# A change to a kernel

A Trainium2 kernel in raw Bass. Each change is traced through the code before it is run; then its result is given, and at the end why.

## The inputs

From the reference program:

~~~python
kernel_name = 'mk_audio_tower_d2_tok_audfeat512_r4_019aff'
~~~

The reference program's inputs, by name, type and shape:

~~~text
x: float32 [32, 500, 64]
L0_tok_weight: float32 [128, 192]
L0_tok_bias: float32 [1, 128]
L0_attn_theta_log: float32 [256]
L0_attn_nu_log: float32 [256]
L0_attn_gamma_log: float32 [256]
L0_attn_B_re: float32 [256, 128]
L0_attn_B_im: float32 [256, 128]
L0_attn_C_re: float32 [128, 256]
L0_attn_C_im: float32 [128, 256]
L0_attn_D: float32 [128, 128]
L0_ffn_gate_weight: float32 [16, 128]
L0_ffn_w1: float32 [16, 512, 128]
L0_ffn_w2: float32 [16, 128, 512]
L1_attn_Wq: float32 [128, 128]
L1_attn_Wk: float32 [128, 128]
L1_attn_Wv: float32 [128, 128]
L1_attn_Wo: float32 [128, 128]
L1_attn_idx_sample: int32 [38]
L1_ffn_w1: float32 [64, 128, 256]
L1_ffn_b1: float32 [64, 256]
L1_ffn_w2: float32 [64, 256, 128]
L1_ffn_b2: float32 [64, 128]
L1_ffn_router_w: float32 [128, 64]
L1_ffn_router_b: float32 [64]
~~~

## The kernel

This version passes the check below. Parts that the changes do not touch are left out, as marked.

~~~python
from contextlib import ExitStack
import concourse.bass as bass
from concourse import mybir
ALU = mybir.AluOpType
ACT = mybir.ActivationFunctionType
X = mybir.AxisListType.X
F32 = mybir.dt.float32
F16 = mybir.dt.float16
BF16 = mybir.dt.bfloat16
I32 = mybir.dt.int32
U32 = mybir.dt.uint32
B, L, D = 32, 166, 128
T = B * L
HALF = L // 2
NT = 2 * B
CH = 2 * L
NC = T // CH
# ... lines 18 to 21 left out
E0, FF0 = 16, 512
FC = FF0 // 128
E1, FF1, TOP1 = 64, 256, 42
HC = FF1 // 128
# ... lines 26 to 29 left out
GE, NG = 16, 4
TW, CW = 128, 384
NTW, NCW = 42, 14
TP = NTW * TW
# ... lines 34 to 36 left out
ST = 384
NST = (2 * T + E0 * (ST - 1)) // ST
SHARE = 1.0 / 64
# ... lines 40 to 42 left out
WARM = 8
# ... lines 44 to 51 left out
def chunk(c):
    return bass.ts(c, CH)
class Kernel:
# ... lines 55 to 63 stand in the diff
GC = GB * LC
TIMES = LC + STEP - 1
TABLE_ANGLE = 60
class RecurrenceTables:
    def __init__(self, nc, k, ctx):
        def sb(name, shape, dt=F32):
            return ctx.enter_context(nc.sbuf_tensor(f"lru_{name}", shape, dt))
# ... lines 71 to 101 left out
        self.done = k.semaphore("lru_tables_ready")
# ... lines 103 to 117 left out
        shape = [128, 2 * STEP, 128]
# ... lines 119 to 203 left out
        for m, turn in enumerate((ang[:, 2], ang[:, 1])):
# ... lines 205 to 223 left out
def constants_and_tokens(nc, k, x, w_tok, bias, tables):
    with ExitStack() as ctx:
# ... lines 226 to 235 left out
        made = k.semaphore("const_made")
        MADE = 8
        block = ctx.enter_context(nc.Block())
        @block.sync
        def _(sp):
            tables.sync_parameters(sp)
            sp.dma_start(wt[:], w_tok).then_inc(w_in, 16)
            sp.dma_start(bs[:], bias).then_inc(w_in, 16)
            for p in range(parts):
                cols = slice(p * per * CH, (p + 1) * per * CH)
                sp.dma_start(xs[:, :, cols], x[:, :, cols]).then_inc(x_in[p], 16)
                if p == 1:
                    tables.sync_weights(sp)
# ... lines 249 to 291 left out
        def _(dve):
            tables.dve_tables(dve, made, MADE)
        @block.scalar
        def _(act):
            act.wait_ge(w_in, 32)
            for c in range(NC):
                act.wait_ge(prod, c + 1)
                nc.scalar.activation(k.h[:, c * CH:(c + 1) * CH], k.bank[:, c % 4, 0:CH], ACT.Identity,
                                     bias=bs[:]).then_inc(h_ready, 1)
                if c == NC // 2:
# ... lines 302 to 308 stand in the diff
        st = ctx.enter_context(nc.sbuf_tensor(f"{name}_st", [tile, 4, tiles], F32))
# ... lines 310 to 313 left out
        root = k.semaphore(f"{name}_root")
# ... lines 315 to 327 stand in the diff
            looped = (count // DEEP - ahead) * DEEP
            with eng.Fori(0, looped // DEEP) as i:
# ... lines 330 to 334 left out
        def _(pe):
            pe.sem_inc(var, DEEP)
            def means(c, j):
                pe.wait_ge(centred, c + 1)
                nc.tensor.matmul(k.bank[:, j, 0:width], k.mean_w[:], k.h[:, span(c)], start=True, stop=True).then_inc(mean, 1)
# ... lines 340 to 371 left out
        def _(act):
            load_table(nc, k, table, ACT.Sqrt)
            def square(c, j):
                act.wait_ge(centred, c + DEEP + 1)
                act.wait_ge(var, c + 1)
                nc.scalar.activation(sq[:, j, :], k.hc[:, span(c)], ACT.Square).then_inc(squared, 1)
            chunks(act, square, 0)
            act.wait_ge(step, 1)
            nc.scalar.activation(st[:, 1], st[:, 0], ACT.Sqrt).then_inc(root, 1)
def recurrence(nc, k, tables):
    a = k.a
    with ExitStack() as ctx:
        def sb(name, shape, dt=F32):
            return ctx.enter_context(nc.sbuf_tensor(f"lru_{name}", shape, dt))
        def sem(name):
            return k.semaphore(f"lru_{name}")
# ... lines 388 to 391 left out
        UB = 3
        diag = sb("diag", [128, 2, 4, HALF])
        ut = sb("ut", [128, UB, STEP, GC])
# ... lines 395 to 402 left out
        wide = sb("wide", [128, 2, piece])
# ... lines 404 to 406 left out
        u_ready = sem("u_ready")
# ... lines 408 to 418 left out
        y_ready = sem("y_ready")
        y_added = sem("y_added")
        raw_in = [sem(f"w0_in{p}") for p in range(2)]
        w_high, w_wide = (sem(f"w0_{n}") for n in ("high", "wide"))
        zeros_made = sem("zeros_made")
        block = ctx.enter_context(nc.Block())
# ... lines 425 to 428 left out
        def _(sp):
            sp.wait_ge(zeros_made, 1)
            sp.dma_start(k.slots.rearrange("(p n) d -> p n d", p=128),
                         zeros[:].unsqueeze(1).broadcast_to([128, NST * ST // 128, 2 * 128])).then_inc(k.zeroed, 16)
            for p in range(NC):
                if p >= 2:
                    sp.wait_ge(w_wide, p - 1)
                sp.dma_start(wst[:, p % 2, :], a["w1"][:, p * piece:(p + 1) * piece]).then_inc(raw_in[p % 2], 16)
            sp.dma_start(k.w0_down, a["w2"].rearrange("p e f d -> p (e f d)")).then_inc(k.w2_in, 16)
# ... lines 438 to 476 left out
            def normed(c):
                g, at = c // PERG, c % PERG * 2
                if g >= UB:
                    dve.wait_ge(y_ready, STEP * (g - UB + 1))
                dve.wait_ge(spread, c + 1)
                whole = L // STEP * STEP
                out = ut[:, g % UB].rearrange("p i (b s) -> p b s i", b=GB)[:, at:at + 2]
                x = k.hc[:, chunk(c)].rearrange("p (b l) -> p b l", b=2)
                r = k.bank[:, c % 2, 0:CH].rearrange("p (b l) -> p b l", b=2)
                v.tensor_tensor(out[:, :, 0:L // STEP], x[:, :, 0:whole].rearrange("p b (s i) -> p b s i", i=STEP),
                                r[:, :, 0:whole].rearrange("p b (s i) -> p b s i", i=STEP), ALU.mult)
                v.tensor_tensor(out[:, :, LC - 1, 0:L - whole], x[:, :, whole:], r[:, :, whole:], ALU.mult).then_inc(u_ready, 1)
# ... lines 489 to 630 left out
class Normed:
    def __init__(self, nc, k, ctx, name, width=CH, tile=HALF):
        self.nc, self.k = nc, k
        self.width, self.tile, self.tiles = width, tile, width // tile
        self.diag = ctx.enter_context(nc.sbuf_tensor(f"{name}_diag", [128, 2, self.tiles, tile], F32))
        self.ut = ctx.enter_context(nc.sbuf_tensor(f"{name}_ut", [128, 2, width], F32))
        self.diag_ready = k.semaphore(f"{name}_diag_ready")
        self.spread = k.semaphore(f"{name}_rstd_spread")
        self.u_ready = k.semaphore(f"{name}_u_ready")
    def pool_diagonal(self, pool, c, j):
        k, shape = self.k, [128, self.tiles, self.tile]
        pool.wait_ge(self.spread, c + 1)
        self.nc.gpsimd.tensor_tensor(
            self.diag[:, j], k.ident[:, 0:self.tile].unsqueeze(1).broadcast_to(shape),
            k.rstd[:, bass.ts(c, self.tiles)].unsqueeze(2).broadcast_to(shape), ALU.mult).then_inc(self.diag_ready, 1)
# ... lines 646 to 651 left out
    def dve_apply(self, dve, c, j):
        dve.wait_ge(self.spread, c + 3)
        self.nc.vector.tensor_tensor(self.ut[:, j, :], self.k.hc[:, bass.ts(c, self.width)], self.k.bank[:, j, 0:self.width],
                                     ALU.mult).then_inc(self.u_ready, 1)
def first_mixture(nc, k):
    a = k.a
    with ExitStack() as ctx:
        def sb(name, shape, dt=F32):
            return ctx.enter_context(nc.sbuf_tensor(f"m0_{name}", shape, dt))
        def sem(name):
            return k.semaphore(f"m0_{name}")
        BIG = float(1 << 20)
# ... lines 664 to 670 stand in the diff
        rows = sb("rows", [128, NTW, E0 + 8])
        left = sb("left", [128, NTW, E0 + 8])
# ... lines 673 to 677 left out
        before = sb("before", [128, 128], F16)
# ... lines 679 to 681 left out
        place = sb("place", [128, E0, NTW])
# ... lines 683 to 690 left out
        owner = sb("owner", [128, NST])
        owner_i = sb("owner_i", [1, NST], I32)
        owned = sb("owned", [NST, 2, E0])
# ... lines 694 to 703 stand in the diff
        first = sem("token_first")
# ... lines 705 to 723 left out
        y_ready = sem("y_ready")
        y_kept = sem("y_kept")
        out = sem("out_ready")
        added = sem("out_added")
        block = ctx.enter_context(nc.Block())
# ... lines 729 to 731 left out
        def span(c):
            return slice(c * CW, (c + 1) * CW)
# ... lines 734 to 738 left out
            return t.rearrange("p (a e) n -> p a (e n)", a=2)
# ... lines 740 to 752 stand in the diff
            g.memset(before[:], 1.0).then_inc(made, 1)
# ... lines 754 to 759 stand in the diff
            g.memset(going[:, :, 0:1], 0.0).then_inc(made, 1)
# ... lines 761 to 763 left out
            pool.wait_ge(second, NCW)
            pool.wait_ge(slots, 1)
            for n in range(NTW):
                rows_n = min(TW, T - n * TW)
# ... lines 768 to 773 stand in the diff
            sc.activation(gi[:, 0:128], k.ident[:], ACT.Copy).then_inc(gate_in, 1)
            sc.activation(scale[:], k.rstd[:, 0:NTW], ACT.Copy, scale=1.0 - SHARE).then_inc(scaled, 1)
            act.wait_ge(scaled, 1)
            for b in range(NCW):
                act.wait_ge(product, b + 1)
                for q in range(3):
                    n = 3 * b + q
                    last = sc.activation(u_tok[:, n, 0], token_banks(b)[:, q, 0:128], ACT.Identity, scale=scale[:, n:n + 1])
                last.then_inc(first, 1)
            act.wait_ge(s, 2)
# ... lines 784 to 790 stand in the diff
            for j in range(PARTS * NST):
# ... lines 792 to 794 left out
        def _(dve):
# ... lines 796 to 801 left out
            def wide(t):
# ... lines 803 to 838 left out
            count, whole, ends, start = few[:, 0], few[:, 1], few[:, 2], few[:, 3]
# ... lines 840 to 848 left out
            v.tensor_tensor(edge[:], place[:], absent[:], ALU.add).then_inc(s, 1)
# ... lines 850 to 853 left out
            link(v.tensor_reduce(spot[:, 1], place[:].rearrange("p e n -> p n e"), X, ALU.max))
            v.tensor_copy(slot[:], spot[:]).then_inc(slots, 1)
# ... lines 856 to 863 stand in the diff
            v.tensor_copy(owner_i[:], owner[0:1]).then_inc(owners, 1)
            v.tensor_scalar(count, upto[:, :, NTW - 1], 1.0, None, ALU.max)
            v.tensor_scalar(owned[:, 0], ends[0:NST], tile_no[0:NST, 0:1], None, ALU.is_gt)
            v.tensor_scalar(owned[:, 1], start[0:NST], tile_no[0:NST, 0:1], None, ALU.is_le).then_inc(s, 1)
            n[0] += 1
            dve.wait_ge(s, n[0])
# ... lines 870 to 877 stand in the diff
            dve.wait_ge(parts_turned, 1)
# ... lines 879 to 886 stand in the diff
        @block.tensor
        def _(pe):
# ... lines 889 to 940 left out
            last.then_inc(y_ready, 1)
            pe.wait_ge(y_kept, 1)
# ... lines 943 to 949 stand in the diff
            return ctx.enter_context(nc.sbuf_tensor(f"ch_{name}", shape, dt))
# ... lines 951 to 954 left out
        self.count = sb("count", [128, L])
# ... lines 956 to 961 left out
        self.kept = k.semaphore("ch_counts_kept")
# ... lines 963 to 1004 left out
def sparse_attention(nc, k):
    a = k.a
    with ExitStack() as ctx:
        def sb(name, shape, dt=F32):
            return ctx.enter_context(nc.sbuf_tensor(f"at_{name}", shape, dt))
        def sem(name):
            return k.semaphore(f"at_{name}")
# ... lines 1012 to 1023 left out
        small_in = sem("small_in")
        made = sem("made")
        step = sem("choose_step")
        step_pe = sem("choose_product")
        with ExitStack() as first:
            def sb1(name, shape, dt=F32):
                return first.enter_context(nc.sbuf_tensor(f"at_{name}", shape, dt))
# ... lines 1031 to 1036 stand in the diff
            pos = sb1("pos", [HALF, 3, NS])
            line = sb1("line", [HALF, 2])
            pick = sb1("pick", [HALF, 2, NS + 1])
            ksm = sb1("ksm", [128, 2, NH, NS + 1])
# ... lines 1041 to 1046 stand in the diff
            kt_copied = sem("kt_copied")
            tok_ready = sem("token_major_ready")
# ... lines 1049 to 1055 left out
            block = first.enter_context(nc.Block())
            def exists(c):
                return not isinstance(c, int) or 0 <= c < NC
# ... lines 1059 to 1070 left out
            @block.sync
            def _(sp):
                for q, name in enumerate(("wq", "wv", "wk")):
# ... lines 1074 to 1090 stand in the diff
                g.memset(hmt[:], 1.0).then_inc(made, 1)
# ... lines 1092 to 1100 left out
                g.affine_select(out=expand[:].rearrange("p b g (h u) -> p (b g h) u", h=HG),
                                in_=expand[:].rearrange("p b g (h u) -> p (b g h) u", h=HG),
                                compare_op=ALU.not_equal, fill=1.0, base=0,
# ... lines 1104 to 1109 stand in the diff
                        act.wait_ge(sc_ready, 4 * (c - 1))
                    nc.scalar.activation(qt[:, j], k.bank[:, 2, 0:CH], ACT.Copy).then_inc(q_copied, 1)
                    act.wait_ge(kt_ready, c + 1)
                    nc.scalar.activation(kt_all[:, chunk(c)], k.bank[:, 3, 0:CH], ACT.Copy).then_inc(kt_copied, 1)
                    if exists(c - 2):
                        act.wait_ge(ks_ready, 2 * (c - 1))
                    for q in range(4):
                        act.wait_ge(tok_ready, 4 * c + q + 1)
                        for m, dst in enumerate((q_all[:, bass.ds(4 * c + q, 1), :].rearrange("p a b -> p (a b)"),
                                                 v_all[:, bass.ds(4 * c + q, 1), :].rearrange("p a b -> p (a b)"),
# ... lines 1120 to 1125 stand in the diff
            @block.vector
            def _(dve):
# ... lines 1128 to 1132 left out
                    dve.wait_ge(step, n[0])
# ... lines 1134 to 1142 stand in the diff
                def work(c, j):
# ... lines 1144 to 1151 left out
                    if isinstance(c, int) and c == COUNT:
# ... lines 1153 to 1160 stand in the diff
                        dve.wait_ge(peaked, m + 1)
                        v.tensor_tensor(m_all[:, q % 2, bass.ds((2 * c + q // 2) * NH, NH)], peak[:, q % 2],
                                        sc[:, :, NS:NS + 1].rearrange("p a b -> p (a b)"), ALU.subtract).then_inc(measured, 1)
                        if isinstance(c, int) and TAKE <= c <= TAKE + NU // 8 and q == 1:
                            choice.dve_round(dve, c - TAKE == NU // 8)
                        if isinstance(c, int) and c == COUNT - 1 and q == 3:
# ... lines 1167 to 1172 stand in the diff
                link(v.tensor_scalar(pos[:, 1], pos[:, 0], 0.0, float(L), ALU.is_lt, ALU.mult))
# ... lines 1174 to 1187 left out
            @block.tensor
# ... lines 1189 to 1207 stand in the diff
                        pe.wait_ge(ks_masked, 2 * c)
# ... lines 1209 to 1241 left out
                        sampled_scores(c, j, q)
# ... lines 1243 to 1248 stand in the diff
                    token_major(0, 0, q)
# ... lines 1250 to 1257 left out
                pe.wait_ge(u_summed, NC)
                pe.wait_ge(q_copied, NC)
                t.matmul(k.bank[:, 2, 0:B], w_qk[:, 1], u_sum[:], start=True, stop=True).then_inc(step_pe, 1)
# ... lines 1261 to 1263 left out
def attend(nc, k, q_all, kt_all, v_all, v_mean, w_o, hmu, choice, expand, uline, urow, hmt):
    with ExitStack() as ctx:
        def sb(name, shape, dt=F32):
            return ctx.enter_context(nc.sbuf_tensor(f"att_{name}", shape, dt))
        def sem(name):
            return k.semaphore(f"att_{name}")
# ... lines 1270 to 1293 left out
        normed = sem("normed")
# ... lines 1295 to 1302 left out
        block = ctx.enter_context(nc.Block())
# ... lines 1304 to 1309 left out
        def exists(b):
            return not isinstance(b, int) or 0 <= b < B
# ... lines 1312 to 1434 left out
        def _(pe):
# ... lines 1436 to 1523 left out
            pe.wait_ge(choice.kept, 3)
# ... lines 1525 to 1528 left out
            for b in range(B, B + 3):
# ... lines 1530 to 1532 left out
                turn(b - 1, b - 1)
                scatter(b - 2, b - 2)
# ... lines 1535 to 1649 stand in the diff
        def sb(name, shape, dt=F32):
            return ctx.enter_context(nc.sbuf_tensor(f"m1_{name}", shape, dt))
        def sem(name):
            return k.semaphore(f"m1_{name}")
# ... lines 1654 to 1656 left out
        NP = NCW // 2
        TB = WB // TW
        PARTS_Y = ((0, 4), (4, TB))
        KEEP = 4
        TURN_AT = 5
        norm = Normed(nc, k, ctx, "m1", CW, TW)
        ut = norm.ut
# ... lines 1664 to 1667 left out
        u_first = sb("u_first", [128, TP], F16)
        u_second = sb("u_second", [128, TP], F16)
# ... lines 1670 to 1680 left out
        small_in = sem("small_in")
        filled = sem("filled")
        u_high = sem("u_high")
        u_low = sem("u_low")
# ... lines 1685 to 1696 left out
        acc_ready = sem("acc_ready")
# ... lines 1698 to 1700 left out
        second_of = [sem(f"hidden_second{c}") for c in range(HC)]
        passed_pool = sem("pool_passed")
        y_ready = [sem(f"y_ready{q}") for q in range(2)]
# ... lines 1704 to 1706 left out
        group_in = sem("group_in")
        stored = sem("result_stored")
        block = ctx.enter_context(nc.Block())
# ... lines 1710 to 1713 left out
        def span(c):
            return slice(c * CW, (c + 1) * CW)
# ... lines 1716 to 1720 left out
        def _(sp):
            for dst, src in ((router[:], a["router"]), (rb[:], a["router_b"].partition_broadcast(128)), (b1[:], a["e_b1"]),
                             (b2[:], a["e_b2"])):
                sp.dma_start(dst, src).then_inc(small_in, 16)
            def weights(grp):
# ... lines 1726 to 1732 stand in the diff
                sp.dma_start(out[:, cols], k.h[:, cols]).then_inc(stored, 16)
            for grp in range(1, NG):
# ... lines 1735 to 1739 left out
        def _(pool):
# ... lines 1741 to 1774 left out
            def u_highs(c):
                if c >= NCW:
                    return
                act.wait_ge(norm.u_ready, c + 1)
                sc.activation(u_first[:, span(c)], ut[:, c % 2], ACT.Copy, scale=1.0 - SHARE).then_inc(u_high, 1)
# ... lines 1780 to 1782 left out
            def biases(p):
                act.wait_ge(bias_ready, p + 1)
                sc.activation(two(acc[:, 2 * p * CW:2 * (p + 1) * CW]), k.bank[:, 6:8, 0:CW], ACT.Copy).then_inc(acc_ready, 1)
# ... lines 1786 to 1825 left out
        def _(dve):
# ... lines 1827 to 1848 left out
            for p in range(NP):
# ... lines 1850 to 1872 left out
# ... lines 1873 to 1882 stand in the diff
                x = it % KEEP
                dve.wait_ge(first_of[0], it + 1)
                v.tensor_tensor(two(h0[:, x, 1]), banks0(it), two(h0[:, x, 0]), ALU.subtract).then_inc(second_of[0], 1)
            def add(it):
# ... lines 1887 to 1892 stand in the diff
                        dve.wait_ge(y_added[q], it - (NWB - 1) * GE + 1 if it % GE == 0 else it + 1)
                    for n in range(start, end):
# ... lines 1895 to 1916 left out
        def _(pe):
# ... lines 1918 to 1926 left out
            def turn(p):
                pe.wait_ge(share_ready, p + 1)
                if p:
                    pe.wait_ge(comb_ready, p)
                for m in range(PT):
                    last = t.transpose(k.bank[0:E1, 2 + m // 3, m % 3 * TW:(m % 3 + 1) * TW], shares[:, p * PT + m], k.ident[:])
                last.then_inc(turned, 1)
            def biases(p):
                pe.wait_ge(comb_ready, p + 1)
                if p:
                    pe.wait_ge(acc_ready, p)
                for m in range(PT):
                    last = t.matmul(k.bank[:, 6 + m // 3, m % 3 * TW:(m % 3 + 1) * TW], comb[:, p % 2, m * TW:(m + 1) * TW], b2[:],
                                    start=True, stop=True)
                last.then_inc(bias_ready, 1)
            for c in range(2):
                norm.pe_spread(pe, c, c)
            pe.wait_ge(small_in, 64)
            for p in range(NP):
                for c in (2 * p, 2 * p + 1):
                    logits_of(c)
                    if c + 2 < NCW:
                        norm.pe_spread(pe, c + 2, c % 2)
                if p:
# ... lines 1951 to 1959 stand in the diff
                    pe.wait_ge(second_of[0], it + 1)
                elif not isinstance(it, int) or it:
                    pe.wait_ge(gelu[1], it)
# ... lines 1963 to 1969 left out
            def down_of(grp, tb, e, q):
                it = number(grp, tb, e)
                start, end = PARTS_Y[q]
# ... lines 1973 to 1992 left out
            def block_of_tokens(grp, tb, older_block, following, done=None):
                for e in range(GE):
# ... lines 1995 to 1997 left out
                    if done is not None and e == TURN_AT:
                        pe.wait_ge(h_added, done + 1)
# ... lines 2000 to 2004 left out
                    elif following:
                        if following[0] != grp:
                            pe.wait_ge(group_in, 64 * following[0])
                        up_of(*following, 0, 0)
# ... lines 2009 to 2018 stand in the diff
# ... lines 2019 to 2029 left out
def audio_tower(nc, a, out):
    k = Kernel()
    k.a = a
    with ExitStack() as ctx:
        def sb(name, shape, dt=F32):
            return ctx.enter_context(nc.sbuf_tensor(name, shape, dt))
        early = []
        def semaphore(name):
            early.append(nc.alloc_semaphore(name=name))
            return early[-1]
        k.semaphore = lambda name: ctx.enter_context(nc.semaphore(name))
        k.bank = ctx.enter_context(nc.psum_tensor("bank", [128, 8, 512], F32))
        k.h = sb("h", [128, TP])
        k.hc = sb("hc", [128, TP])
# ... lines 2044 to 2049 left out
        k.sel = sb("sel", [128, E0 + 1, 128], F16)
        k.weights = sb("weights", [128, 2, 4, GE * HC * 128], F16)
        k.w0_split = k.semaphore("w0_split")
# ... lines 2053 to 2061 stand in the diff
            constants_and_tokens(nc, k, a["x"], a["w_tok"], a["bias"], tables)
            norm_statistics(nc, k, "n1", 3)
            recurrence(nc, k, tables)
# ... lines 2065 to 2077 stand in the diff
    import concourse.bacc as bacc
# ... lines 2079 to 2114 left out
~~~

## The check

Each version is built for the chip and then run in the instruction-level simulator with its race detector on. The run must end, and the outputs must be finite and agree with the reference within bounds. A version can fail by a data race, a semaphore race, a deadlock, NaN or inf, wrong values, a read of memory that it has not written, or a refusal by the build. The simulator fills memory that was never written with NaN and refuses most reads of bytes that still belong to an earlier tile. The race detector takes semaphore waits and drains, with what follows from them, as order. Queue order serves between TensorE's matmuls and transposes, except in the row-tile case below; on another engine it does not order a compute instruction's write after an earlier compute instruction's read, whatever the distance. It also counts as data races, when nothing orders them, two engines on one PSUM bank and 32-partition quadrant, reads included; two matmuls from different row tiles of one tiling mode into one bank and quadrant; and two Pool instructions in which different Q7 cores both read or both write the same 16 partitions, the cores being counted from each operand's start partition. A wait on an engine's compute instruction covers its earlier compute instructions. Most reads of SBUF or PSUM bytes last written under another tensor's name are refused, padding included.

## Change 1, to the kernel above

~~~diff
--- before.py
+++ after.py
@@ -55,9 +55,9 @@
     pass
 def load_table(nc, k, n, function):
     nc.scalar.activation(k.cells[:, n + 1:n + 2], k.cells[:, 0:1], function)
-def warm_up(nc, k):
-    for _ in range(WARM):
-        nc.tensor.matmul(k.bank[:, 7, :], k.sel[:, 0, :], k.sel[:, 0:4, :].rearrange("p a b -> p (a b)"), start=True, stop=True)
+def warm_up(nc, k, bank=7, count=WARM):
+    for _ in range(count):
+        nc.tensor.matmul(k.bank[:, bank, :], k.sel[:, 0, :], k.sel[:, 0:4, :].rearrange("p a b -> p (a b)"), start=True, stop=True)
 STEP = 4
 LC = -(-L // STEP)
 GB = 8
@@ -302,7 +302,7 @@
                     tables.act_sines(act)
             tables.act_turned_inputs(act)
 DEEP, AHEAD = 4, 3
-def norm_statistics(nc, k, name, table, pieces=None, width=CH, tile=HALF, count=NC):
+def norm_statistics(nc, k, name, table, width=CH, tile=HALF, count=NC):
     tiles = count * (width // tile)
     with ExitStack() as ctx:
         sq = ctx.enter_context(nc.sbuf_tensor(f"{name}_sq", [128, DEEP, width], F32))
@@ -315,13 +315,6 @@
         step = k.semaphore(f"{name}_step")
         block = ctx.enter_context(nc.Block())
         v = k.bank[0:tile, DEEP, 0:tiles]
-        if pieces:
-            @block.sync
-            def _(sp):
-                k.expert_weights.sync_pieces(sp, *pieces)
-            @block.gpsimd
-            def _(pool):
-                k.expert_weights.pool_pieces(pool, *pieces)
         def span(c):
             return bass.ts(c, width)
         def chunks(eng, work, ahead=1):
@@ -664,7 +657,8 @@
         RING, SETS, PARTS = 6, 4, 2
         FP = FC // PARTS
         HALF_E = E0 // 2
-        late = LateWeights(nc, k, ctx)
+        expert_weights = ExpertWeights(nc, k, ctx)
+        PIECE_EVERY, FIRST_KEPT = 4, 10
         gi = sb("gi", [128, 128 + E0])
         scale = sb("scale", [128, NTW])
         u_tok = sb("u_tok", [128, NTW, 2, 128], F16)
@@ -694,10 +688,11 @@
         part = sb("part", [128, NST, FC])
         part_t = sb("part_t", [NST, FC * 128])
         hsum = sb("hsum", [128, FC, E0 * E0])
-        ym = sb("ym", [E0, 128])
+        ym = sb("ym", [128, 128])
         xt = sb("xt", [128, RING, 2, ST], F16)
         rt = k.hc[0:E0, :]
         gate_in = sem("gate_in")
+        cleared = sem("outputs_cleared")
         made = sem("made")
         scaled = sem("rstd_scaled")
         product = sem("token_product")
@@ -740,13 +735,22 @@
         @block.sync
         def _(sp):
             sp.dma_start(gi[:, 128:], a["gate"]).then_inc(gate_in, 16)
-            late.sync_pieces(sp)
+            for n in range(2):
+                expert_weights.sync_load(sp, n)
+            for n in range(PIECES_SENDING):
+                expert_weights.sync_load(sp, n + 2)
+                expert_weights.sync_keep(sp, n)
             sp.wait_ge(sent, 16 * 2 * NTW)
             for j in range(NST):
                 if j >= RING:
                     sp.wait_ge(up, PARTS * (j - RING + 1))
                 sp.dma_start_transpose(xt[:, j % RING], k.slots[j * ST:(j + 1) * ST, :]).then_inc(x_in[j % RING], 16)
-            late.sync_kept(sp)
+                n = PIECES_SENDING + (j - FIRST_KEPT) // PIECE_EVERY
+                if j >= FIRST_KEPT and (j - FIRST_KEPT) % PIECE_EVERY == 0 and n < PIECES_ALL:
+                    expert_weights.sync_load(sp, n + 2)
+                    expert_weights.sync_keep(sp, n)
+            assert FIRST_KEPT + (PIECES_ALL - PIECES_SENDING - 1) * PIECE_EVERY < NST
+            expert_weights.sync_all_kept(sp)
         @block.gpsimd
         def _(pool):
             g = nc.gpsimd
@@ -754,6 +758,7 @@
             g.memset(every[:], 1.0).then_inc(made, 1)
             g.memset(going[:], 1.0).then_inc(made, 1)
             g.memset(hsum[:], 0.0).then_inc(made, 1)
+            g.memset(ym[:], 0.0).then_inc(cleared, 1)
             g.iota(line[:], [[1, NST]], base=0, channel_multiplier=0, allow_small_or_imprecise_dtypes=True).then_inc(made, 1)
             g.iota(tile_no[:], [[0, 1]], base=0, channel_multiplier=1, allow_small_or_imprecise_dtypes=True).then_inc(made, 1)
             pool.wait_ge(made, 6)
@@ -768,6 +773,8 @@
                 for m in range(2):
                     g.indirect_dma_start(out=k.slots, out_offset=bass.IndirectOffsetOnAxis(ap=slot[0:rows_n, m, n:n + 1], axis=0),
                                          in_=u_tok[0:rows_n, n].rearrange("p a b -> p (a b)"), in_offset=None).then_inc(sent, 16)
+            for n in range(PIECES_SENDING, PIECES_ALL):
+                expert_weights.pool_piece(pool, n)
         @block.scalar
         def _(act):
             sc = nc.scalar
@@ -784,7 +791,7 @@
             sc.activation(gap[:], gap[:], ACT.Exp).then_inc(expd, 1)
             for c in range(NCW):
                 for i in (2 * c, 2 * c + 1):
-                    late.act_piece(act, i)
+                    expert_weights.act_piece(act, i)
                 act.wait_ge(turned, c + 1)
                 sc.activation(rt[:, span(c)], k.bank[0:E0, c % 4, 0:CW], ACT.Copy).then_inc(rt_ready, 1)
             load_table(nc, k, 1, ACT.Silu)
@@ -856,8 +863,8 @@
             link(v.tensor_reduce(tot[:, 0], gap[:], X, ALU.add))
             link(v.reciprocal(tot[:, 1], tot[:, 0]))
             v.tensor_tensor(wt[:], gap[:], wide(tot[:, 1]), ALU.mult).then_inc(shared, 1)
-            for i in range(late.count // 2):
-                late.dve_piece(dve, i)
+            for i in range(PIECES_SENDING // 2):
+                expert_weights.dve_piece(dve, i)
             link(v.tensor_tensor(past[:], line[:].unsqueeze(2).broadcast_to([128, NST, E0 - 1]),
                                  ends[:, 0:E0 - 1].unsqueeze(1).broadcast_to([128, NST, E0 - 1]), ALU.is_ge))
             link(v.tensor_reduce(owner[:], past[:], X, ALU.add))
@@ -870,8 +877,8 @@
             link(v.tensor_tensor(owned[:, 0], owned[:, 0], owned[:, 1], ALU.mult))
             link(v.reciprocal(few[:, 4], count))
             link(v.tensor_tensor(owned[:, 0], owned[:, 0], few[0:NST, 4], ALU.mult))
-            for i in range(late.count // 2, late.count):
-                late.dve_piece(dve, i)
+            for i in range(PIECES_SENDING // 2, PIECES_SENDING):
+                expert_weights.dve_piece(dve, i)
             for j in range(PARTS * NST):
                 dve.wait_ge(silu, j + 1)
                 v.tensor_reduce(part[:, j // PARTS, j % PARTS * FP:(j % PARTS + 1) * FP], set_banks(j), X, ALU.add).then_inc(summed, 1)
@@ -879,8 +886,9 @@
             v.tensor_copy(part_t[:], k.bank[0:NST, 0, :]).then_inc(parts_kept, 1)
             dve.wait_ge(by_expert, 1)
             v.tensor_copy(hsum[:, :, 0:E0 * E0:E0 + 1], k.bank[:, 1, 0:FC * E0].rearrange("p (f e) -> p f e", f=FC)).then_inc(gathered, 1)
+            dve.wait_ge(cleared, 1)
             dve.wait_ge(y_ready, 1)
-            v.tensor_copy(ym[:], k.bank[0:E0, 7, 0:128]).then_inc(y_kept, 1)
+            v.tensor_copy(ym[0:E0], k.bank[0:E0, 7, 0:128]).then_inc(y_kept, 1)
             for c in range(NCW):
                 dve.wait_ge(out, c + 1)
                 v.tensor_tensor(k.h[:, span(c)], k.h[:, span(c)], k.bank[:, c % 4, 0:CW], ALU.add).then_inc(added, 1)
@@ -943,7 +951,7 @@
             for c in range(NCW):
                 if c >= 4:
                     pe.wait_ge(added, c - 3)
-                t.matmul(k.bank[:, c % 4, 0:CW], ym[:], rt[:, span(c)], start=True, stop=True).then_inc(out, 1)
+                t.matmul(k.bank[:, c % 4, 0:CW], ym[:], k.hc[:, span(c)], start=True, stop=True).then_inc(out, 1)
 class Choice:
     def __init__(self, nc, k, ctx):
         def sb(name, shape, dt=F32):
@@ -1031,6 +1039,12 @@
             norm = Normed(nc, k, first, "at")
             ut = norm.ut
             w_qk = sb1("w_qk", [128, 3, 128])
+            w_wide = sb1("w_wide", [128, 3, 128])
+            w_first = sb1("w_first", [128, 3, 128], F16)
+            w_second = sb1("w_second", [128, 3, 128], F16)
+            u_first = sb1("u_first", [128, 2, CH], F16)
+            u_second = sb1("u_second", [128, 2, CH], F16)
+            factors = (w_first, u_first), (w_second, u_second)
             qt = sb1("qt", [128, 2, CH])
             kx = sb1("kx", [HALF, 2, 4, 128])
             idx = sb1("idx", [HALF, NS], I32)
@@ -1041,6 +1055,11 @@
             peak = sb1("peak", [HALF, 2, NH])
             m_all = sb1("m_all", [HALF, 2, 2 * 128])
             u_sum = sb1("u_sum", [128, B])
+            w_high = sem("w_high")
+            w_widened = sem("w_widened")
+            w_low = sem("w_low")
+            u_high = sem("u_high")
+            u_low = sem("u_low")
             qt_ready = sem("qt_ready")
             q_copied = sem("q_copied")
             kt_ready = sem("kt_ready")
@@ -1074,17 +1093,20 @@
                     sp.dma_start(w_qk[:, q], a[name]).then_inc(small_in, 16)
                 sp.dma_start(w_o[:], a["wo"]).then_inc(small_in, 16)
                 sp.dma_start(idx[:], a["idx"].partition_broadcast(HALF)).then_inc(small_in, 16)
-                k.expert_weights.sync_pieces(sp, *PIECES_SAMPLE)
+                for m in range(4):
+                    sp.dma_start(k.weights[:, 0, m], k.kept[0, :, m]).then_inc(k.first_group_in, 16)
             @block.gpsimd
             def _(pool):
                 g = nc.gpsimd
                 g.iota(line[:], [[HALF, 2]], base=0, channel_multiplier=1,
                        allow_small_or_imprecise_dtypes=True).then_inc(made, 1)
-                first, end = PIECES_SAMPLE
+                for c in range(2):
+                    norm.pool_diagonal(pool, c, c)
                 for c in range(NC):
-                    norm.pool_diagonal(pool, c, c % 2)
-                    if 1 <= c <= end - first:
-                        k.expert_weights.pool_pieces(pool, first + c - 1, first + c)
+                    pool.wait_ge(u_high, c + 1)
+                    g.tensor_tensor(u_second[:, c % 2], ut[:, c % 2], u_first[:, c % 2], ALU.subtract).then_inc(u_low, 1)
+                    if c + 2 < NC:
+                        norm.pool_diagonal(pool, c + 2, c % 2)
                 g.iota(uline[:], [[1, NU]], base=1, channel_multiplier=0, allow_small_or_imprecise_dtypes=True)
                 g.iota(urow[:, 0:1], [[0, 1]], base=0, channel_multiplier=1,
                        allow_small_or_imprecise_dtypes=True).then_inc(made, 1)
@@ -1104,6 +1126,11 @@
                                 pattern=[[-1, 128], [0, NU]], channel_multiplier=1).then_inc(made, 1)
             @block.scalar
             def _(act):
+                def u_highs(c, j):
+                    act.wait_ge(norm.u_ready, c + 1)
+                    if exists(c - 2):
+                        act.wait_ge(tok_ready, 4 * (c - 1))
+                    nc.scalar.activation(u_first[:, j], ut[:, j], ACT.Copy, scale=1.0 - SHARE).then_inc(u_high, 1)
                 def work(c, j):
                     act.wait_ge(qt_ready, c + 1)
                     if exists(c - 2):
@@ -1120,6 +1147,12 @@
                                                  kx[:, j, q])):
                             last = nc.scalar.activation(dst, k.bank[0:HALF, 4 + q % 2, m * 128:(m + 1) * 128], ACT.Copy)
                         last.then_inc(kx_copied, 1)
+                        if q == 2 and exists(c + 1):
+                            u_highs(c + 1, 1 - j)
+                act.wait_ge(small_in, 80)
+                nc.scalar.activation(w_first[:], w_qk[:], ACT.Copy).then_inc(w_high, 1)
+                nc.scalar.activation(w_wide[:], w_qk[:], ACT.Copy, scale=1.0 / SHARE).then_inc(w_widened, 1)
+                u_highs(0, 0)
                 chunks(act, work)
                 act.wait_ge(step_pe, 1)
                 nc.scalar.activation(v_mean[:], k.bank[:, 2, 0:B], ACT.Copy, scale=1.0 / L)
@@ -1134,9 +1167,10 @@
                 norm.dve_start(dve)
                 def normed(c, j):
                     if exists(c - 2):
-                        dve.wait_ge(tok_ready, 4 * (c - 1))
+                        dve.wait_ge(u_low, c - 1)
                         dve.wait_ge(u_summed, c - 1)
                     norm.dve_apply(dve, c, j)
+                def u_sums(c, j):
                     dve.wait_ge(norm.u_ready, c + 1)
                     v.tensor_reduce(u_sum[:, bass.ts(c, 2)], ut[:, j].rearrange("p (b l) -> p b l", b=2), X,
                                     ALU.add).then_inc(u_summed, 1)
@@ -1153,8 +1187,10 @@
                         choice.dve_keep(dve, 0, CHOICE_COLS)
                     for q in range(4):
                         m = 4 * c + q
+                        if q == 1 and exists(c + 2):
+                            normed(c + 2, j)
                         if q == 3 and exists(c + 2):
-                            normed(c + 2, j)
+                            u_sums(c + 2, j)
                         sc = score_bank(j, q).rearrange("p (h s) -> p h s", h=NH)
                         dve.wait_ge(sc_ready, m + 1)
                         v.tensor_reduce(peak[:, q % 2], sc[:, :, 0:NS], X, ALU.max).then_inc(peaked, 1)
@@ -1167,6 +1203,11 @@
                             choice.dve_number(dve, 0)
                 normed(0, 0)
                 normed(1, 1)
+                dve.wait_ge(w_high, 1)
+                dve.wait_ge(w_widened, 1)
+                v.scalar_tensor_tensor(w_second[:], w_first[:], 1.0 - 1.0 / SHARE, w_wide[:], ALU.mult, ALU.add).then_inc(w_low, 1)
+                u_sums(0, 0)
+                u_sums(1, 1)
                 dve.wait_ge(small_in, 80)
                 dve.wait_ge(made, 1)
                 link(v.tensor_copy(pos[:, 0], idx[:]))
@@ -1189,19 +1230,25 @@
             def _(pe):
                 t = nc.tensor
                 def query(c, j):
-                    pe.wait_ge(norm.u_ready, c + 1)
+                    pe.wait_ge(u_low, c + 1)
                     if exists(c - 1):
                         pe.wait_ge(q_copied, c)
-                    t.matmul(k.bank[:, 2, 0:CH], w_qk[:, 0], ut[:, j], start=True, stop=True).then_inc(qt_ready, 1)
+                    for m, (w, u) in enumerate(factors):
+                        last = t.matmul(k.bank[:, 2, 0:CH], w[:, 0], u[:, j], start=(m == 0), stop=(m == 1))
+                    last.then_inc(qt_ready, 1)
                 def key(c, j):
                     if exists(c - 1):
                         pe.wait_ge(kt_copied, c)
-                    t.matmul(k.bank[:, 3, 0:CH], w_qk[:, 2], ut[:, j], start=True, stop=True).then_inc(kt_ready, 1)
+                    for m, (w, u) in enumerate(factors):
+                        last = t.matmul(k.bank[:, 3, 0:CH], w[:, 2], u[:, j], start=(m == 0), stop=(m == 1))
+                    last.then_inc(kt_ready, 1)
                 def token_major(c, j, q):
                     if q >= 2 or exists(c - 1):
                         pe.wait_ge(kx_copied, 4 * c + q - 1)
-                    t.matmul(k.bank[0:HALF, 4 + q % 2, 0:384], ut[:, j, q * HALF:(q + 1) * HALF],
-                             w_qk[:].rearrange("p a b -> p (a b)"), start=True, stop=True).then_inc(tok_ready, 1)
+                    for m, (w, u) in enumerate(factors):
+                        last = t.matmul(k.bank[0:HALF, 4 + q % 2, 0:384], u[:, j, q * HALF:(q + 1) * HALF],
+                                        w[:].rearrange("p a b -> p (a b)"), start=(m == 0), stop=(m == 1))
+                    last.then_inc(tok_ready, 1)
                 def samples(c, j, b):
                     pe.wait_ge(kx_copied, 4 * c + 2 * b + 2)
                     if exists(c - 1):
@@ -1243,6 +1290,7 @@
                 for j in range(2):
                     norm.pe_spread(pe, j, j)
                 pe.wait_ge(small_in, 80)
+                pe.wait_ge(w_low, 1)
                 query(0, 0)
                 key(0, 0)
                 for q in range(4):
@@ -1535,115 +1583,66 @@
 PIECES = 4
 PIECE = GE * HC * 128 // PIECES
 GROUP = 2 * PIECES
-PIECES_N3, PIECES_SAMPLE, PIECES_SENDING = (0, 3), (3, 2 * GROUP), (2 * GROUP, NG * GROUP)
+PIECES_ALL, PIECES_SENDING = NG * GROUP, 3 * GROUP
 class ExpertWeights:
     def __init__(self, nc, k, ctx):
         def sb(name, shape, dt=F32):
             return ctx.enter_context(nc.sbuf_tensor(f"ew_{name}", shape, dt))
         self.nc, self.k = nc, k
         self.raw = sb("raw", [128, 2, PIECE])
-        self.left = sb("left", [128, PIECE])
+        self.wide = sb("wide", [128, 2, PIECE])
         self.made = sb("made", [128, 2, 2, PIECE], F16)
         self.raw_in = [k.semaphore(f"ew_raw_in{p}") for p in range(2)]
+        self.kept_out = [k.semaphore(f"ew_kept_out{p}") for p in range(2)]
         self.rounded = k.semaphore("ew_rounded")
         self.raw_read = k.semaphore("ew_raw_read")
         self.widened = k.semaphore("ew_widened")
         self.split = k.semaphore("ew_split")
-    def place(self, n):
-        mat, cols = n % GROUP // PIECES, slice(n % PIECES * PIECE, (n % PIECES + 1) * PIECE)
-        if n < GROUP:
-            return self.k.weights[:, 0, 2 * mat:2 * mat + 2, cols]
-        return self.made[:, n % 2]
     def sync_load(self, sp, n):
+        if n >= PIECES_ALL:
+            return
         src = self.k.a["e_w1"] if n % GROUP < PIECES else self.k.a["e_w2"]
         if n >= 2:
             sp.wait_ge(self.raw_read, n - 1)
         first = n // GROUP * GE * HC * 128 + n % PIECES * PIECE
         sp.dma_start(self.raw[:, n % 2, :], src[:, first:first + PIECE]).then_inc(self.raw_in[n % 2], 16)
     def sync_keep(self, sp, n):
-        if n < GROUP:
-            return
         mat, cols = n % GROUP // PIECES, slice(n % PIECES * PIECE, (n % PIECES + 1) * PIECE)
         sp.wait_ge(self.split, n + 1)
-        sp.dma_start(self.k.kept[n // GROUP - 1, :, 2 * mat:2 * mat + 2, cols], self.made[:, n % 2]).then_inc(self.k.kept_out[n % 2], 16)
-    def sync_pieces(self, sp, first, end):
-        self.sync_load(sp, first)
-        for n in range(first, end):
-            if n + 1 < end:
-                self.sync_load(sp, n + 1)
-            self.sync_keep(sp, n)
-        if end == 2 * GROUP:
-            for p in range(2):
-                sp.wait_ge(self.k.kept_out[p], 16 * GROUP // 2)
-    def pool_pieces(self, pool, first, end):
-        g = self.nc.gpsimd
-        for n in range(first, end):
-            raw, left, out = self.raw[:, n % 2, :], self.left[:], self.place(n)
-            pool.wait_ge(self.raw_in[n % 2], 16 * (n // 2 + 1))
-            if n - 2 >= GROUP:
-                pool.wait_ge(self.k.kept_out[n % 2], 16 * ((n - GROUP) // 2))
-            g.tensor_copy(out[:, 0], raw).then_inc(self.rounded, 1)
-            pool.wait_ge(self.rounded, n + 1)
-            if n:
-                pool.wait_ge(self.split, n)
-            g.tensor_tensor(left, raw, out[:, 0], ALU.subtract).then_inc(self.raw_read, 1)
-            pool.wait_ge(self.raw_read, n + 1)
-            g.tensor_scalar(left, left, 1.0 / SHARE, 1.0, ALU.mult, ALU.mult).then_inc(self.widened, 1)
-            pool.wait_ge(self.widened, n + 1)
-            g.tensor_tensor(out[:, 1], left, out[:, 0], ALU.add).then_inc(self.split, 1)
-class LateWeights:
-    def __init__(self, nc, k, ctx):
-        def sb(name, shape, dt=F32):
-            return ctx.enter_context(nc.sbuf_tensor(f"lw_{name}", shape, dt))
-        self.nc, self.k = nc, k
-        self.raw = sb("raw", [128, 2, PIECE])
-        self.wide = sb("wide", [128, 2, PIECE])
-        self.made = sb("made", [128, 2, 2, PIECE], F16)
-        self.raw_in = [k.semaphore(f"lw_raw_in{p}") for p in range(2)]
-        self.kept_out = [k.semaphore(f"lw_kept_out{p}") for p in range(2)]
-        self.rounded = k.semaphore("lw_rounded")
-        self.widened = k.semaphore("lw_widened")
-        self.split = k.semaphore("lw_split")
-        self.first, self.end = PIECES_SENDING
-        self.count = self.end - self.first
-    def sync_pieces(self, sp):
-        def load(i):
-            if i >= self.count:
-                return
-            n = self.first + i
-            src = self.k.a["e_w1"] if n % GROUP < PIECES else self.k.a["e_w2"]
-            if i >= 2:
-                sp.wait_ge(self.widened, i - 1)
-            first = n // GROUP * GE * HC * 128 + n % PIECES * PIECE
-            sp.dma_start(self.raw[:, i % 2, :], src[:, first:first + PIECE]).then_inc(self.raw_in[i % 2], 16)
-        load(0)
-        load(1)
-        for i in range(self.count):
-            n = self.first + i
-            mat, cols = n % GROUP // PIECES, slice(n % PIECES * PIECE, (n % PIECES + 1) * PIECE)
-            load(i + 2)
-            sp.wait_ge(self.split, i + 1)
-            sp.dma_start(self.k.kept[n // GROUP - 1, :, 2 * mat:2 * mat + 2, cols], self.made[:, i % 2]).then_inc(self.kept_out[i % 2], 16)
-    def sync_kept(self, sp):
+        sp.dma_start(self.k.kept[n // GROUP, :, 2 * mat:2 * mat + 2, cols], self.made[:, n % 2]).then_inc(self.kept_out[n % 2], 16)
+    def sync_all_kept(self, sp):
         for p in range(2):
-            sp.wait_ge(self.kept_out[p], 16 * self.count // 2)
-    def act_piece(self, act, i):
-        if i >= self.count:
+            sp.wait_ge(self.kept_out[p], 16 * PIECES_ALL // 2)
+    def act_piece(self, act, n):
+        if n >= PIECES_SENDING:
             return
-        j = i % 2
-        act.wait_ge(self.raw_in[j], 16 * (i // 2 + 1))
-        if i >= 2:
-            act.wait_ge(self.kept_out[j], 16 * (i // 2))
+        j = n % 2
+        act.wait_ge(self.raw_in[j], 16 * (n // 2 + 1))
+        if n >= 2:
+            act.wait_ge(self.kept_out[j], 16 * (n // 2))
         self.nc.scalar.activation(self.made[:, j, 0], self.raw[:, j], ACT.Copy).then_inc(self.rounded, 1)
-        if i >= 2:
-            act.wait_ge(self.split, i - 1)
-        self.nc.scalar.activation(self.wide[:, j], self.raw[:, j], ACT.Copy, scale=1.0 / SHARE).then_inc(self.widened, 1)
-    def dve_piece(self, dve, i):
-        j = i % 2
-        dve.wait_ge(self.rounded, i + 1)
-        dve.wait_ge(self.widened, i + 1)
+        if n >= 2:
+            act.wait_ge(self.split, n - 1)
+        self.nc.scalar.activation(self.wide[:, j], self.raw[:, j], ACT.Copy, scale=1.0 / SHARE).then_inc(self.raw_read, 1)
+    def dve_piece(self, dve, n):
+        j = n % 2
+        dve.wait_ge(self.rounded, n + 1)
+        dve.wait_ge(self.raw_read, n + 1)
         self.nc.vector.scalar_tensor_tensor(self.made[:, j, 1], self.made[:, j, 0], 1.0 - 1.0 / SHARE, self.wide[:, j], ALU.mult,
                                             ALU.add).then_inc(self.split, 1)
+    def pool_piece(self, pool, n):
+        g, j = self.nc.gpsimd, n % 2
+        raw, wide, out = self.raw[:, j], self.wide[:, j], self.made[:, j]
+        pool.wait_ge(self.raw_in[j], 16 * (n // 2 + 1))
+        pool.wait_ge(self.kept_out[j], 16 * (n // 2))
+        g.tensor_copy(out[:, 0], raw).then_inc(self.rounded, 1)
+        pool.wait_ge(self.rounded, n + 1)
+        pool.wait_ge(self.split, n - 1)
+        g.tensor_tensor(wide, raw, out[:, 0], ALU.subtract).then_inc(self.raw_read, 1)
+        pool.wait_ge(self.raw_read, n + 1)
+        g.tensor_scalar(wide, wide, 1.0 / SHARE, 1.0, ALU.mult, ALU.mult).then_inc(self.widened, 1)
+        pool.wait_ge(self.widened, n - PIECES_SENDING + 1)
+        g.tensor_tensor(out[:, 1], wide, out[:, 0], ALU.add).then_inc(self.split, 1)
 def second_mixture(nc, k, out):
     a = k.a
     with ExitStack() as ctx:
@@ -1726,7 +1725,7 @@
                 if grp >= 2:
                     sp.wait_ge(y_ready[1], (grp - 1) * NWB * GE + KEEP)
                 for m in range(4):
-                    sp.dma_start(k.weights[:, grp % 2, m], k.kept[grp - 1, :, m]).then_inc(group_in, 16)
+                    sp.dma_start(k.weights[:, grp % 2, m], k.kept[grp, :, m]).then_inc(group_in, 16)
             def store(tb):
                 cols = slice(tb * WB, min((tb + 1) * WB, T))
                 sp.wait_ge(h_added, tb + 1)
@@ -1873,10 +1872,8 @@
                 link(v.scalar_tensor_tensor(ex[:, j], work[:, :, 0:E1], CUT, ex[:, j], ALU.is_gt, ALU.mult))
                 link(v.tensor_reduce(r[:, 4], ex[:, j], X, ALU.add))
                 v.reciprocal(r[:, 5], r[:, 4]).then_inc(shared, 1)
-            dve.sem_inc(second_of[0], 2)
             for q in range(2):
                 dve.sem_inc(y_added[q], 1)
-            dve.wait_ge(acc_ready, NP)
             def second(it):
                 if it < 0:
                     return
@@ -1887,6 +1884,8 @@
                 if it < 0:
                     return
                 tb, e = it // GE % NWB, it // (GE * NWB) * GE + it % GE
+                if it == 0:
+                    dve.wait_ge(acc_ready, NP)
                 for q, (start, end) in enumerate(PARTS_Y):
                     dve.wait_ge(y_ready[q], it + 1 + q * KEEP)
                     if it >= NWB * GE or it % GE:
@@ -1951,9 +1950,6 @@
                     turn(p - 1)
                 if p >= 2:
                     biases(p - 2)
-            turn(NP - 1)
-            biases(NP - 2)
-            biases(NP - 1)
             def up_of(grp, tb, e, c):
                 it = number(grp, tb, e)
                 if c == 0:
@@ -2009,10 +2005,16 @@
                     if done is not None and e == TURN_AT - 1:
                         pe.wait_ge(gelu[1], number(grp, tb, e) + 1)
                         sums(done)
-            pe.wait_ge(k.expert_weights.split, GROUP)
+            biases(NP - 2)
+            pe.wait_ge(k.first_group_in, 64)
+            pe.wait_ge(u_low, NCW)
+            pe.sem_inc(second_of[0], 2)
+            pe.sem_inc(y_ready[1], KEEP)
+            warm_up(nc, k, 0, 3 * WARM)
+            up_of(0, 0, 0, 0)
+            turn(NP - 1)
+            biases(NP - 1)
             pe.wait_ge(acc_ready, NP)
-            pe.sem_inc(y_ready[1], KEEP)
-            up_of(0, 0, 0, 0)
             for grp in range(NG):
                 last_group = grp == NG - 1
                 block_of_tokens(grp, 0, (grp - 1, NWB - 1) if grp else None, (grp, 1))
@@ -2053,9 +2055,9 @@
         k.w2_in = k.semaphore("w0_down_in")
         k.zeroed = k.semaphore("slots_zeroed")
         k.slots = nc.dram_tensor("expert_slots", (NST * ST, 2 * 128), F16, kind="Internal").ap()
-        k.kept = nc.dram_tensor("expert_factors", (NG - 1, 128, 4, GE * HC * 128), F16, kind="Internal").ap()
+        k.kept = nc.dram_tensor("expert_factors", (NG, 128, 4, GE * HC * 128), F16, kind="Internal").ap()
         k.comb = nc.dram_tensor("expert_shares", (E1, TP), F32, kind="Internal").ap()
-        k.kept_out = [k.semaphore(f"expert_factors_out{p}") for p in range(2)]
+        k.first_group_in = k.semaphore("first_group_in")
         with ExitStack() as inner:
             lasting, k.semaphore = k.semaphore, semaphore
             tables = RecurrenceTables(nc, k, inner)
@@ -2065,13 +2067,11 @@
             k.semaphore = lasting
             nc.clear_and_free_semaphores(early)
             nc.all_engine_barrier()
-        norm_statistics(nc, k, "n2", 4, None, CW, TW, NCW)
+        norm_statistics(nc, k, "n2", 4, CW, TW, NCW)
         first_mixture(nc, k)
-        with ExitStack() as inner:
-            k.expert_weights = ExpertWeights(nc, k, inner)
-            norm_statistics(nc, k, "n3", 5, PIECES_N3)
-            sparse_attention(nc, k)
-            norm_statistics(nc, k, "n4", 6, None, CW, TW, NCW)
+        norm_statistics(nc, k, "n3", 5)
+        sparse_attention(nc, k)
+        norm_statistics(nc, k, "n4", 6, CW, TW, NCW)
         second_mixture(nc, k, out)
 def kernel(**i):
     import numpy as np
~~~

### Trace

1. Hunks in order.
   - `warm_up` gains `bank` and `count`.
   - `norm_statistics` loses `pieces` and its SP and Pool blocks.
   - `first_mixture` builds `ExpertWeights` in place of `LateWeights`. `ym` becomes `[128, 128]`, and `cleared` is new.
   - SP loads and keeps pieces 0 to 23 early and 24 to 31 in the transpose loop. Pool runs `pool_piece` for 24 to 31, ACT and DVE handle 0 to 23.
   - The output matmul reads all 128 rows of `k.hc`.
   - The sampling block gets fp16 factors `w_first`, `w_second`, `u_first`, `u_second` with five semaphores, and loads `k.weights[:, 0]`.
   - `ExpertWeights` is rewritten.
   - `second_mixture` moves the priming increments, warm-up, last `turn` and `biases`.
   - `k.kept` holds four groups, and `first_group_in` is new.

2. Space. PIECE = 16*2*128/4 = 1024. `raw` 8192, `wide` 8192 and `made` 8192 bytes equal the old `LateWeights`. `ym` stays 512 bytes per partition. The sampling block gains 1536 + 768 + 768 + 1328 + 1328 = 5728 bytes and sheds the enclosing `ew_` tensors of 8192 + 4096 + 8192. No growth there.

3. Do rows 16 to 127 of `ym` and `k.hc` hold finite data? `g.memset(ym[:], 0.0).then_inc(cleared, 1)` fills all rows. DVE does `dve.wait_ge(cleared, 1)` before writing `ym[0:E0]`, and PE waits `y_kept`, which carries both. `k.hc` was centred by n2 with width 384 and count 14, which is 5376 columns = TP. ACT overwrites only rows 0 to 15. Zero times finite adds nothing. Closed by the `cleared` wait.

4. SP piece loop. Loads 0 and 1 go first. At n = 0, load 2 waits `raw_read` >= 1 and keep 0 waits `split` >= 1. At n = 12, load 14 waits 13 and keep 12 waits 13. At n = 22, load 24 waits `raw_read` >= 23 and keep 22 waits `split` >= 23. At n = 23, load 25 waits `raw_read` >= 24 and keep 23 waits `split` >= 24. ACT and DVE supply 24 of each, so no deadlock here. Later, j = 10, 14, ..., 38 gives n = 24..31. The assertion needs 38 < NST, and NST = (10624 + 16*383)//384 = 43. Loads stop at 31. The final wait 16*32//2 = 256 per parity matches 16 keeps.

5. Three semaphores now have two producing engines: `rounded` and `raw_read` from ACT then Pool, `split` from DVE then Pool. Is Pool's first increment ordered after ACT's and DVE's last? Pool piece 24 has these waits before its first increment: `raw_in[0]` >= 16*13 and `kept_out[0]` >= 16*12. The first needs load 24, issued after `raw_read` >= 23, that is, after ACT's wide copy of piece 22. The second needs keep 22, issued after `split` >= 23, that is, after DVE's piece 22. Neither says anything of piece 23.

6. Does some earlier Pool wait cover piece 23? Pool waits `second` and `slots` before the sends. `v.tensor_copy(slot[:], spot[:]).then_inc(slots, 1)` stands ahead of `dve_piece(dve, i)` on DVE, so it carries nothing of piece 23. Pool's sends need no later DVE progress in the printed lines. The suspicion stays open.

7. Follow it. `g.tensor_copy(out[:, 0], raw).then_inc(self.rounded, 1)` for 24 may run when ACT has made 23 increments. DVE's piece 23 waits `rounded` >= 24, which 23 from ACT plus 1 from Pool meet. Its second wait, `raw_read` >= 24, has the same flaw. Pool's subtract waits `rounded` >= 25, so ACT has rounded 23. ACT's wide copy of 23 is still a separate instruction behind it, and Pool's increment can be the 24th. DVE could then read `wide[:, 1]` before ACT fills it.

8. Consequences on SP. Load 25 waits `raw_read` >= 24 before overwriting `raw[:, 1]`. With Pool's increment counted it may start while ACT still reads that half. Keep 23 waits `split` >= 24. Pool's add for 24 waits `raw_read` >= 25, so ACT is done, but DVE's piece 23 may not be. Pool's `split` can be the 24th and keep 23 would send half-made data. Then `kept_out[1]` >= 192 lets Pool begin 25 into `made[:, 1]`.

9. Would timing hide this? Pool issues 84 indirect DMAs before piece 24. The Trainium skill's DMA page gives about 1 µs to first byte for software descriptor generation, so piece 23 is probably finished by then and the values right. That is timing, not an order: the waits of step 5 are the only links, and the check takes waits as order. The two increments and DVE's wait remain unordered.

10. Sampling block. ACT `u_highs(0, 0)` needs `u_ready` 1, from DVE `normed(0, 0)`. `w_low` needs `w_high` and `w_widened`, which ACT issues before `u_highs`. PE waits `w_low` after its two spreads, so the start has no cycle. `u_first[:, j]` for c = 2 is rewritten after `tok_ready` >= 4. Pool's `u_second` write waits `u_high` c + 1, which inherits it. `normed(2, 0)` waits `u_low` >= 1 and `u_summed` >= 1, covering Pool, ACT through Pool, and the DVE sum. At the last chunk `exists(c + 1)` stops `u_highs`, so NC are made. Each product is an ordinary two-matmul group with `start=(m == 0)`. Closed by `act.wait_ge(tok_ready, 4 * (c - 1))`.

11. `k.weights[:, 0]` is loaded from `k.kept[0]` after `sync_all_kept` and the end of `first_mixture`. PE waits `first_group_in` >= 64, four DMAs of 16. Groups 1 to 3 now index `grp`. Closed.

12. `second_mixture`. PE does `sem_inc(second_of[0], 2)`; DVE's increments follow `first_of[0]`, which follows `up_of` on PE after that increment. Those two producers are therefore ordered, unlike step 5. Warm-up in bank 0 follows `u_low` >= NCW, hence DVE's reads of the spread banks. Which banks the logits use is left out. `turn(NP - 1)` uses banks 2 and 3 and waits shares; DVE's `add(0)` takes over the `acc_ready` wait. No printed cycle.

13. Ranking. The handover at pieces 23 and 24 is met first, on every schedule as a missing order: waits for 24 on `rounded`, `raw_read` and `split` can be met by Pool's increment. The data hazards of steps 7 and 8 need an unlucky timing that 84 sends make unlikely. Forecast: a semaphore race in `first_mixture`; the remaining doubt is whether the detector reports increments that arrive late in the simulated run.

Verdict before the run: it fails with a semaphore race (chance of passing: 27 in 100).

### Result

The version failed with a semaphore race.

~~~text
SemaphoreRace: Pool (I-2308) increments semaphore 114:ew_rounded from 24 to 25 and is not ordered after DVE (I-3056)'s wait for it >= 24, which can be met by Activation (I-2584) (incremented it to 24) and also by this update: on hardware the wait may pass after either.
~~~

## Trying a fix

Step 7 already found it: the DVE wait for `ew_rounded` >= 24 is piece 23's, and Pool's increment from 24 to 25 belongs to piece 24. Pool must first wait for `split` >= `PIECES_SENDING`, which also closes `raw_read` and `split` on SP.

~~~diff
--- before.py
+++ after.py
@@ -774,4 +774,5 @@
                     g.indirect_dma_start(out=k.slots, out_offset=bass.IndirectOffsetOnAxis(ap=slot[0:rows_n, m, n:n + 1], axis=0),
                                          in_=u_tok[0:rows_n, n].rearrange("p a b -> p (a b)"), in_offset=None).then_inc(sent, 16)
+            pool.wait_ge(expert_weights.split, PIECES_SENDING)
             for n in range(PIECES_SENDING, PIECES_ALL):
                 expert_weights.pool_piece(pool, n)
~~~

The 24th `split` follows DVE's waits for piece 23, which follow ACT's 24th `rounded` and `raw_read`. Pool's increments therefore come after every increment that the DVE and SP waits for 24 count. No cycle shows: the sends are issued first, and pieces 0 to 23 do not wait for them in printed lines. The remaining risk is a later fault, in the sampling block or in `second_mixture`, where bank use is partly left out. Chance of passing: 80 in 100.

The patched version passed the check.

The run confirms that the added wait removes the race and that no other fault shows in the check; the patched version was not run on a chip. It cures the fault and keeps the change, giving up only the overlap of Pool's work on piece 24 with the work of ACT and DVE on piece 23. "Pool must first wait" is too strong: Pool semaphores of its own for `rounded`, `raw_read` and `split`, with the waits of SP and Pool adapted, could also serve.

## Why change 1 failed

For a wait for at least a count, a further increment is safe when it is ordered after the wait, or after the increments that the wait counted. The message shows the rule at work: an increment ordered after neither, which can meet the wait in place of a counted one, is a race.

In the kernel before the change, `LateWeights` (ACT and DVE) and the Pool-only `ExpertWeights` had separate semaphores, with one producer each.

A chip could be harmed (not run). If Pool's `raw_read` increment is the 24th, DVE may read `wide[:, 1]` before ACT fills it, and load 25 may overwrite `raw[:, 1]` early. For this, ACT's wide copy of piece 23 must still be unfinished when keep 22 has landed and Pool has subtracted for piece 24.

The trace in hindsight. Step 5 decided it, and steps 6 and 7 carried it to DVE's wait for 24.

Step 1 is false in placing the loads of 24 to 31 in the transpose loop. Loads 24 and 25 are issued in the early loop, at n = 22 and 23, as step 4 has it; only their keeps come later.

Step 1 is also false in saying that `second_mixture` moves the warm-up: the diff adds the call `warm_up(nc, k, 0, 3 * WARM)` there and removes none.

Step 12's order through `first_of[0]` rested on left-out lines.

The result settles step 13's doubt: the detector reports an increment that arrives late. Step 8's hazards on `raw[:, 1]` and `made[:, 1]` are absent from the patched version, where Pool makes no increment for piece 24 before DVE has finished piece 23.

To carry over. When a second engine starts to increment a counted semaphore, check each wait that does not count one of its increments: if that increment can meet the wait in place of a counted one, it must be ordered after the wait, or after the increments which the wait counts. Giving the new engine its own semaphore also serves.
